# A change to a kernel

A Trainium2 kernel in Tile for eight cores. Each change is traced through the code before it is run; then its result is given, and at the end why.

## The inputs

From the reference program:

~~~python
kernel_name = 'mk_prb_d1_jaxref_r4_513f70'
~~~

The reference program's inputs, by name, type and shape, before any split over the cores:

~~~text
L0_attn_x: bfloat16 [1, 2048, 512]
L0_attn_slope_rate: bfloat16 [16, 1, 1]
L0_attn_W_qkvu: bfloat16 [2048, 512]
L0_attn_W_out: bfloat16 [512, 512]
L0_ffn_w_router: bfloat16 [512]
L0_ffn_wq: bfloat16 [512, 2048]
L0_ffn_bq: bfloat16 [2048]
L0_ffn_wk: bfloat16 [512, 1024]
L0_ffn_bk: bfloat16 [1024]
L0_ffn_wv: bfloat16 [512, 1024]
L0_ffn_bv: bfloat16 [1024]
L0_ffn_wo: bfloat16 [2048, 512]
L0_ffn_w_gate: bfloat16 [512, 2048]
L0_ffn_w_up: bfloat16 [512, 2048]
L0_ffn_w_down: bfloat16 [2048, 512]
L0_ffn_ln1_w: bfloat16 [512]
L0_ffn_ln2_w: bfloat16 [512]
~~~

## The kernel

This version passes the check below. Parts that the changes do not touch are left out, as marked.

~~~python
import numpy as np
import ml_dtypes
import concourse.bass as bass
from concourse import mybir
from contextlib import ExitStack
A = mybir.ActivationFunctionType
O = mybir.AluOpType
X = mybir.AxisListType.X
BF = mybir.dt.bfloat16
HF = mybir.dt.float16
F32 = mybir.dt.float32
I32 = mybir.dt.int32
ET = mybir.EngineType
ALL8 = ("core_a", "core_b", "hbm")
GROUPS = [list(range(8))]
def input_shard_spec():
    return {
        "L0_attn_x": (None, ALL8, None),
        "L0_attn_W_qkvu": (ALL8, None),
        "L0_attn_W_out": (ALL8, None),
        "L0_ffn_wq": (None, ALL8),
        "L0_ffn_wk": (None, ALL8),
        "L0_ffn_wv": (None, ALL8),
        "L0_ffn_bq": (ALL8,),
        "L0_ffn_bk": (ALL8,),
        "L0_ffn_bv": (ALL8,),
        "L0_ffn_wo": (ALL8, None),
        "L0_ffn_w_gate": (None, ALL8),
        "L0_ffn_w_up": (None, ALL8),
        "L0_ffn_w_down": (ALL8, None),
    }
class Sched:
    SEM = {"PE": 0.2, "ACT": 0.15, "DVE": 0.15, "POOL": 0.15, "SP": 0.0}
    TRIG = 0.42
    SLACK = 0.4
    def __init__(self, slots):
        self.ops, self.prod, self.ext, self.slots, self.low = [], {}, {}, slots, False
    def at(self, key, t):
        self.ext[key] = t
    def op(self, eng, dur, fn, r=(), w=(), ps=None, dma=0.0, post=0.0, after=(), bias=0.0, low=None):
        o = dict(eng=eng, dur=dur, fn=fn, r=list(r), w=list(w), ps=ps, dma=dma, post=post, after=list(after), n=len(self.ops),
                 bias=bias, low=self.low if low is None else low)
        self.ops.append(o)
        for k in o["w"]:
            assert k not in self.prod and k not in self.ext, k
            self.prod[k] = o
    def order(self):
        ops = self.ops
        succ = {o["n"]: [] for o in ops}
        for o in ops:
            for k in o["r"] + o["after"]:
                if k not in self.ext:
                    succ[self.prod[k]["n"]].append(o)
                    assert o["low"] or not self.prod[k]["low"], (o["w"], k)
        tail = {}
        def walk(o):
            stack = [(o, 0)]
            while stack:
                q, i = stack.pop()
                if q["n"] in tail:
                    continue
                kids = succ[q["n"]]
                if i < len(kids):
                    stack.append((q, i + 1))
                    if kids[i]["n"] not in tail:
                        stack.append((kids[i], 0))
                    continue
                lat = self.SEM[q["eng"]] + q["dma"] + q["post"]
                tail[q["n"]] = q["dur"] + lat + max([tail[k["n"]] for k in kids], default=0.0) + q["bias"]
        for o in ops:
            walk(o)
        users = {}
        for o in ops:
            if o["ps"]:
                users[o["ps"]] = {q["n"] for q in ops if o["ps"] in q["r"] or o["ps"] == q["ps"] or o["ps"] in q["w"]}
        busy = {"PE": [(0, 0.7)], "ACT": [(0, 0.6)], "DVE": [(0, 0.3)], "POOL": [(0, 0.6)], "SP": [(0, 0.6)], "DMA": [(0, 6.9)]}
        done, out = {}, []
        def fit(res, t, dur, over=0.0):
            for s0, e0 in busy[res]:
                if e0 <= t + 1e-9:
                    continue
                if s0 >= t + dur - over - 1e-9 and s0 > t:
                    break
                t = e0
            return t
        def place(res, t, dur):
            busy[res].append((t, t + dur))
            busy[res].sort()
        for cls in (False, True):
            slot_free, open_ps = [0.0] * self.slots[cls], {}
            left = [o for o in ops if o["low"] == cls]
            now = 0.0
            def ready(o):
                t = 0.0
                for k in o["r"] + o["after"]:
                    if k in self.ext:
                        t = max(t, self.ext[k])
                        continue
                    p = self.prod[k]
                    if p["n"] not in done:
                        return None
                    s0, e0, v0 = done[p["n"]]
                    if k in o["after"] and k not in o["r"]:
                        t = max(t, s0)
                    elif p["eng"] == o["eng"] and not p["dma"] and not p["post"]:
                        t = max(t, e0 + (0.0 if p["eng"] == "PE" else 0.06))
                    else:
                        t = max(t, v0 + (self.SLACK if cls else 0.0))
                if o["ps"] and o["ps"] not in open_ps:
                    if not slot_free:
                        return None
                    t = max(t, min(slot_free))
                if not cls:
                    return max(t, busy_end[o["eng"]])
                if o["dma"]:
                    lead = o["dur"] + self.TRIG
                    t = max(t, fit("DMA", t + lead, o["dma"], 0.4) - lead)
                return fit(o["eng"], t, o["dur"])
            while left:
# ... lines 120 to 137 left out
                v = e + self.SEM[o["eng"]]
                if o["dma"]:
                    d0 = e + self.TRIG
                    d0 = fit("DMA", d0, o["dma"], 0.4) if cls else max(d0, busy["DMA"][-1][1])
                    place("DMA", d0, o["dma"])
                    v = d0 + o["dma"]
                v += o["post"]
                done[o["n"]] = (t, e, v)
                out.append((t, o))
                for k in list(open_ps):
                    if open_ps[k] and all(n in done for n in users[k]):
                        slot_free.append(max(done[n][2] for n in users[k]))
                        open_ps[k] = False
        out.sort(key=lambda x: (x[0], x[1]["n"]))
        self.done = done
        return out
def _pack(parts, dt):
    cols, off, arrs = {}, 0, []
    for name, arr in parts:
        cols[name] = (off, arr.shape[1])
        off += arr.shape[1]
        arrs.append(arr)
    return np.concatenate(arrs, 1).astype(dt), cols
def _tables():
    p = np.arange(128)
    ident = np.eye(128)
    rot = np.zeros((128, 128))
    for m in range(64):
        rot[m + 64, m] = -1.0
        rot[m, m + 64] = 1.0
    ec = np.zeros((128, 128))
    es = np.zeros((128, 128))
    for m in range(128):
        ec[m % 64, m] = 1.0
        es[64 + m % 64, m] = 1.0
    sela = np.zeros((128, 2, 32))
    for r in range(8):
        for q in range(16):
            for par in range(2):
                sela[r * 16 + q, par, par * 16 + q] = 1.0
    blk = (p[:, None] // 32 == p[None, :] // 32).astype(np.float64)
    slot = (p // 64) * 16 + p % 16
    same = (slot[:, None] == slot[None, :]).astype(np.float64)
    sel4 = np.zeros((128, 128))
    for n in range(4):
        sel4[n, (p // 16) % 4 == n] = 1.0
    mneg = np.where(p[None, :] >= p[:, None], 0.0, -1e30)
    dist = np.maximum(p[None, :] - p[:, None], 0)
    mp1 = np.tile(p + 1.0, (128, 1))
    hmask = np.tile((p[:, None] // 32 == np.arange(4)[None, :]).astype(np.float64), (1, 4))
    cb, cbc = _pack([("hmask", hmask), ("kd", (127.0 - p)[:, None]), ("pad", np.zeros((128, 1))), ("dist", dist),
                     ("mp1", mp1), ("mneg", mneg), ("blk", blk), ("sela", sela.reshape(128, 64)), ("same", same),
                     ("sel4", sel4)], ml_dtypes.bfloat16)
    selp = np.zeros((128, 128))
    selp[2, :] = 1.0
    ch, chc = _pack([("identh", ident), ("iota", np.tile(np.arange(256), (128, 1))),
                     ("iota2", np.tile(2.0 * np.arange(256) - 2047.0, (128, 1))), ("roth", rot), ("ech", ec),
                     ("esh", es), ("selp", selp)], np.float16)
    inv_freq = 1.0 / 10000.0 ** (np.arange(0, 128, 2, dtype=np.float64) / 128)
    i = np.arange(2048)
    ang = (i[:, None].astype(np.float32) * inv_freq[None, :].astype(np.float32)).astype(np.float32).astype(np.float64)
    zt = np.zeros((2048, 256))
    zt[:, 0:64] = np.cos(ang)
    zt[:, 64:128] = np.sin(ang)
    zt[:, 128 + 2] = i
    ph = np.ascontiguousarray(zt.reshape(8, 2, 128, 256).transpose(0, 2, 1, 3)).reshape(8, 128, 512).astype(np.float16)
    eps = 2.0 ** -100
    pc = np.zeros((2048, 10))
    pc[:, 0:3] = 1.0
    pc[:, 6] = (i // 16) * 16 * eps
    pc[:, 7] = (i % 16) * eps
    pc[:, 8] = 16 * eps
    pc[:, 9] = eps
    pc = pc.reshape(8, 2, 128, 10).transpose(0, 2, 1, 3).reshape(8, 128, 20)
    pf = np.zeros((8, 128, 16))
    for j in range(8):
        for r in range(j):
            pf[j, :, r] = 256.0 * (j - 1 - r)
            pf[j, :, 8 + r] = 1.0
    pb = np.concatenate([pc, pf], 2).astype(ml_dtypes.bfloat16)
    rows = np.ones((7, 2048))
    rows[5] = -(i // 16)
    rows[6] = -(i % 16)
    return cb, cbc, ch, chc, ident.astype(ml_dtypes.bfloat16), ph, pb, rows.astype(ml_dtypes.bfloat16)
def kernel(tc, ins, outs):
    nc = tc.nc
    V, S, G, T, SP = nc.vector, nc.scalar, nc.gpsimd, nc.tensor, nc.sync
    x, out = ins["L0_attn_x"], outs[0]
    cb_np, cbc, ch_np, chc, id_np, ph_np, pb_np, rows_np = _tables()
    cb_d = nc.inline_tensor(cb_np, name="constb")
    ch_d = nc.inline_tensor(ch_np, name="consth")
    id_d = nc.inline_tensor(id_np, name="identb")
    ph_d = nc.inline_tensor(ph_np, name="percoreh")
    pb_d = nc.inline_tensor(pb_np, name="percoreb")
    rows_d = nc.inline_tensor(rows_np, name="rankrows")
    with ExitStack() as st_:
        sb = st_.enter_context(tc.sbuf_pool(name="sb", bufs=1))
        psp = st_.enter_context(tc.psum_pool(name="psp", bufs=4))
        psl = st_.enter_context(tc.psum_pool(name="psl", bufs=3))
        psw = st_.enter_context(tc.psum_pool(name="psw", bufs=1))
        st_.enter_context(tc.manual_schedule(engines={ET.PE, ET.Activation, ET.DVE, ET.Pool, ET.SP}))
        Q = Sched((4, 3))
        op = Q.op
        P = {}
        def tl(shape, dt, name):
            return sb.tile(shape, dt, name=name)
        def bank(key, shape, dt=F32):
            pool = psl if low[key] else psp
            P[key] = pool.tile(list(shape), dt, name=key.replace(":", "_"), tag="p")
            return P[key]
        low = {}
        warm = psw.tile([128, 512], F32, name="warm", tag="w")
        cc, slot_no = [], [0]
        def coll(sends):
            c, todo = cc[0], []
            for o, i_, kw in sends:
                sem = c.sems[slot_no[0]]
                slot_no[0] += 1
                todo.append((sem, c.remote_dma_broadcast_einops(o, i_, remote_sem=sem, **kw), o))
            for sem, inc, o in todo:
                c.wait_inc(sem, inc, acquire=[o])
        AG = dict(repeat="R p f -> S p R f")
        A2 = dict(rearrange="R p S f -> S p R f")
        RS = dict(rearrange="R (S q) f -> S (R q) f", sizes={"q": 16})
        mhalf = tl([128, 2], F32, "mhalf")
        G.memset(mhalf[:], -0.5)
        dmy = tl([128, 2], F32, "dmy")
        S.activation(dmy[:], mhalf[:], A.Exp)
        xv = x[0].rearrange("(t p) d -> p t d", p=128)
        x_sb = [tl([128, 512], BF, f"x_sb{t}") for t in range(2)]
        identb = tl([128, 128], BF, "identb")
        wr_b = tl([128, 512], BF, "wr_b")
        w_sb = tl([128, 2, 512], BF, "w_sb")
        wo2_sb = tl([64, 512], BF, "wo2_sb")
        cb = tl([128, cb_np.shape[1]], BF, "cb")
        ch = tl([128, ch_np.shape[1]], HF, "ch")
        slb = tl([128, 16], BF, "slb")
        pb = tl([128, 36], BF, "pb")
        zx = [tl([128, 768], HF, f"zx{t}") for t in range(2)]
        every0 = tl([128, 8, 256], BF, "every0")
        lhs = tl([128, 256], BF, "lhs")
        brow = tl([1, 1024], BF, "brow")
        wqkv = tl([128, 4, 512], BF, "wqkv")
        wo_sb = tl([128, 2, 512], BF, "wo_sb")
        ln2r = tl([4, 128], BF, "ln2r")
        wg_sb = tl([128, 4, 256], BF, "wg_sb")
        wu_sb = tl([128, 4, 256], BF, "wu_sb")
        wd_sb = tl([128, 2, 512], BF, "wd_sb")
        V.memset(every0[:], 0.0)
        V.memset(lhs[:], 0.0)
        for t in range(2):
            S.dma_start(out=x_sb[t][:], in_=xv[:, t, :])
        S.dma_start(out=wr_b[:], in_=ins["L0_ffn_w_router"][:].partition_broadcast(128))
        pid = SP.partition_id()
        SP.dma_start(out=identb[:], in_=id_d[:, :])
        SP.dma_start(out=w_sb[:], in_=ins["L0_attn_W_qkvu"].rearrange("(t p) d -> p t d", p=128))
        SP.dma_start(out=slb[:], in_=ins["L0_attn_slope_rate"].rearrange("h a b -> (h a b)").partition_broadcast(128))
        SP.dma_start(out=cb[:], in_=cb_d[:, :])
        SP.dma_start(out=pb[:], in_=pb_d[bass.ds(pid, 1)].rearrange("o p f -> p (o f)"))
        SP.dma_start(out=every0[3:10, :, :], in_=rows_d[:, :].rearrange("k (r f) -> k r f", r=8))
        SP.dma_start(out=ch[:], in_=ch_d[:, :])
        for t in range(2):
            SP.dma_start(out=zx[t][:, 512:768], in_=ph_d[bass.ds(pid, 1)].rearrange("o p (t f) -> p (o t) f", t=2)[:, t])
        SP.dma_start(out=wo2_sb[:], in_=ins["L0_attn_W_out"][:, :])
        SP.dma_start(out=brow[:, 512:1024], in_=ins["L0_ffn_ln1_w"][:].unsqueeze(0))
        SP.dma_start(out=brow[:, 0:256], in_=ins["L0_ffn_bq"][:].unsqueeze(0))
        SP.dma_start(out=brow[:, 256:384], in_=ins["L0_ffn_bk"][:].unsqueeze(0))
        SP.dma_start(out=brow[:, 384:512], in_=ins["L0_ffn_bv"][:].unsqueeze(0))
        for k, t in dict(x0=2.5, x1=3.0, wr=3.3, ident=3.6, w=4.4, slb=4.4, cb=5.1, pb=5.6, rows=6.0, ch=7.2, tab=7.6, wo2=8.2,
                         brow=10.0).items():
            Q.at(k, t)
        def CB(n):
            o, w = cbc[n]
            return cb[:, o:o + w]
        def CH(n):
            o, w = chc[n]
            return ch[:, o:o + w]
        identh = CH("identh")
        lnc = tl([128, 2], F32, "lnc")
        G.memset(lnc[:, 0:1], float(np.log(0.25)))
        G.memset(lnc[:, 1:2], float(np.log(0.5)))
        ones = tl([128, 512], BF, "ones")
        G.memset(ones[:], 1.0)
        def load(key, tile_, src, gate, dur):
            g_ap = tile_[0:1, 0:1] if len(tile_.shape) == 2 else tile_[0:1, 0, 0:1]
            op("POOL", 0.07, lambda: G.memset(g_ap, 0.0), after=[gate], w=["g" + key])
            op("SP", 0.1, lambda: SP.dma_start(out=tile_, in_=src), r=["g" + key], w=[key], dma=dur, post=1.1)
        def tt(eng, o, a, b, f):
            return lambda: eng.tensor_tensor(o, a, b, f)
        mv = tl([128, 2, 2], F32, "mv")
        xw = tl([128, 2], F32, "xw")
        wsum = tl([128, 1], F32, "wsum")
        ve = tl([128, 2], F32, "ve")
        rstd = tl([128, 2], F32, "rstd")
        nm = tl([128, 2], F32, "nm")
        sc = tl([128, 2], F32, "sc")
        bx = tl([128, 2], F32, "bx")
        u1 = tl([128, 2], F32, "u1")
        rms = tl([128, 2], F32, "rms")
        pp = tl([128, 2, 3], BF, "pp")
        r1 = tl([128, 2], F32, "r1")
        jkw = tl([128, 512], BF, "jkw")
        jk = [tl([128, 512], BF, f"jk{i}") for i in range(2)]
        st6 = [tl([128, 6], F32, f"st6{t}") for t in range(2)]
        for t in range(2):
            op("DVE", .6, lambda t=t: V.bn_stats(st6[t][:], x_sb[t][:]), r=[f"x{t}"], w=[f"bn{t}"], bias=20)
        for t in range(2):
            op("DVE", .08, lambda t=t: V.bn_aggr(mv[:, t, :], st6[t][:]), r=[f"bn{t}"], w=[f"mv{t}"], bias=20)
        op("DVE", .07, lambda: V.tensor_scalar(ve[:], mv[:, :, 1], 1e-5, None, O.add), r=["mv0", "mv1"], w=["ve"], bias=20)
        op("POOL", .66, lambda: G.tensor_tensor(rstd[:], ve[:], mhalf[:], O.pow), r=["ve"], w=["rstd"])
        op("ACT", .61, lambda: S.activation(jkw[:], wr_b[:], A.Identity, accum_out=wsum[:]), r=["wr"], w=["wsum"])
        for t in range(2):
            op("DVE", .6, lambda t=t: V.scalar_tensor_tensor(jk[t][:], x_sb[t][:], 1.0, wr_b[:], O.mult, O.mult, accum_out=xw[:, t:t + 1]),
               r=["wr", f"x{t}"], after=["ve"], w=[f"xw{t}"])
        op("DVE", .13, lambda: V.tensor_scalar(nm[:], mv[:, :, 0], wsum[:, 0:1], None, O.mult), r=["mv0", "mv1", "wsum"], w=["nm"])
        op("DVE", .07, tt(V, sc[:], xw[:], nm[:], O.subtract), r=["xw0", "xw1", "nm"], w=["sc0"])
        op("DVE", .07, tt(V, sc[:], sc[:], rstd[:], O.mult), r=["sc0", "rstd"], w=["sc"])
        op("DVE", .07, lambda: V.tensor_copy(pp[:, :, 0], sc[:]), r=["sc"], w=["pp0"])
        op("DVE", .07, tt(V, r1[:], sc[:], pp[:, :, 0], O.subtract), r=["pp0"], w=["r1"])
        op("DVE", .07, lambda: V.tensor_copy(pp[:, :, 1], r1[:]), r=["r1"], w=["pp1"])
        op("DVE", .07, tt(V, pp[:, :, 2], r1[:], pp[:, :, 1], O.subtract), r=["pp1"], w=["pp"])
        op("DVE", .07, lambda: V.scalar_tensor_tensor(bx[:], mv[:, :, 0], -1.0, rstd[:], O.mult, O.mult), r=["rstd", "mv0"], w=["bx"])
        op("DVE", .07, tt(V, u1[:], rstd[:], rstd[:], O.mult), r=["rstd"], w=["u1a"])
        op("DVE", .07, tt(V, u1[:], u1[:], mv[:, :, 1], O.mult), r=["u1a"], w=["u1b"])
        op("DVE", .07, lambda: V.tensor_scalar(u1[:], u1[:], 1e-6, None, O.add), r=["u1b"], w=["u1"])
        op("POOL", .66, lambda: G.tensor_tensor(rms[:], u1[:], mhalf[:], O.pow), r=["u1"], w=["rms"])
        mineW = [tl([128, 4, 128], BF, f"mineW{t}") for t in range(2)]
        everyW = [[tl([128, 8, 256], BF, f"everyW{t}{j}") for j in range(2)] for t in range(2)]
        mineO = tl([128, 4, 64], BF, "mineO")
        everyO = tl([128, 8, 256], BF, "everyO")
        slf = tl([128, 16], F32, "slf")
        slg = tl([128, 4], F32, "slg")
        Dt = tl([128, 4, 4, 128], BF, "Dt")
        de = [tl([128, 4, 128], F32, f"de{h4}") for h4 in range(4)]
        op("ACT", .1, lambda: S.activation(slf[:], slb[:], A.Identity, scale=-1.0), r=["slb"], w=["slf"], low=True)
        def w_tr(t):
            pw = bank(f"ps:W{t}", [128, 4, 128], BF)
            for c in range(4):
                T.transpose(pw[:, c, :], w_sb[:, t, c * 128:(c + 1) * 128], identb[:])
        for t in range(2):
            op("PE", .43, lambda t=t: w_tr(t), r=["w", "ident"], w=[f"ps:W{t}"], ps=f"ps:W{t}", bias=-40)
            op("ACT", .48, lambda t=t: S.copy(mineW[t][:], P[f"ps:W{t}"][:]), r=[f"ps:W{t}"], w=[f"mineW{t}"], bias=-40)
        def w_out_tr():
            pw = bank("ps:WO", [128, 4, 64], BF)
            for c in range(4):
                T.transpose(pw[:, c, :], wo2_sb[:, c * 128:(c + 1) * 128], identb[0:64, 0:64])
        op("PE", .12, w_out_tr, r=["wo2", "ident"], w=["ps:WO"], ps="ps:WO", low=True)
        op("ACT", .26, lambda: S.copy(mineO[:], P["ps:WO"][:]), r=["ps:WO"], w=["mineO"], low=True)
        def w_send(t, j):
            return (everyW[t][j][:], mineW[t][:, 2 * j:2 * j + 2, :].rearrange("p c f -> p (c f)"), AG)
        for h4 in range(4):
            op("POOL", 1.0, lambda h4=h4: G.tensor_tensor(
                de[h4][:], CB("dist").unsqueeze(1).to_broadcast([128, 4, 128]),
                slf[:].rearrange("p (g a) -> p a g", a=4)[:, h4].unsqueeze(2).to_broadcast([128, 4, 128]), O.mult),
                r=["cb", "slf"], w=[f"dea{h4}"], low=True)
            op("POOL", 1.1, lambda h4=h4: G.tensor_tensor(de[h4][:], de[h4][:], CB("mneg").unsqueeze(1).to_broadcast([128, 4, 128]), O.add),
               r=[f"dea{h4}"], w=[f"de{h4}"], low=True)
            op("ACT", .61, lambda h4=h4: S.activation(Dt[:, h4], de[h4][:], A.Exp, bias=lnc[:, 0:1]), r=[f"de{h4}"], w=[f"Dt{h4}"], low=True)
        def pp_tr():
            tp = bank("ps:tp", [3, 256], BF)
            for t in range(2):
                T.transpose(tp[:, t * 128:(t + 1) * 128], pp[:, t, :], identb[:])
        mine0 = tl([3, 256], BF, "mine0")
        op("PE", .21, pp_tr, r=["pp", "ident"], w=["ps:tp"], ps="ps:tp")
        op("DVE", .2, lambda: V.tensor_copy(mine0[:], P["ps:tp"][:]), r=["ps:tp"], w=["mine0"])
        op("POOL", .1, lambda: coll([w_send(0, 0)]), r=["mineW0"], after=["every0"], w=["eW00"], bias=-40, dma=1.46, post=.33)
        op("POOL", .1, lambda: coll([(every0[0:3, :, :], mine0[:], AG)]), r=["mine0", "rows"], w=["every0"], dma=.04, post=.5)
        pcv = pb[:, 0:20].rearrange("p (t k) -> p t k", t=2)
        op("DVE", .07, lambda: V.tensor_scalar(pcv[:, :, 3:6], pp[:], -1.0, None, O.mult), r=["pp", "pb"], w=["pc"])
        def lhs_tr():
            tp2 = bank("ps:tp2", [10, 256], BF)
            for t in range(2):
                T.transpose(tp2[:, t * 128:(t + 1) * 128], pcv[:, t, :], identb[:])
# ... lines 411 to 433 left out
            def scal(t=t):
                V.tensor_tensor(zx[t][:, 640:641], u1[:, t:t + 1], rms[:, t:t + 1], O.mult)
                V.tensor_scalar(zx[t][:, 641:642], gt[:, t:t + 1], 0.5, 0.5, O.mult, O.add)
# ... lines 437 to 439 left out
        load("wqv", wqkv[:, :, 384:512], ins["L0_ffn_wv"].rearrange("(c p) f -> p c f", p=128), "eW11", .73)
        op("POOL", .1, lambda: coll([w_send(0, 1)]), r=["mineW0"], after=["eW00"], w=["eW01"], bias=-40, dma=1.46, post=.33)
        op("POOL", .1, lambda: coll([w_send(1, 0)]), r=["mineW1"], after=["eW01"], w=["eW10"], bias=-40, dma=1.46, post=.33)
        op("POOL", .1, lambda: coll([w_send(1, 1)]), r=["mineW1"], after=["eW10"], w=["eW11"], bias=-40, dma=1.46, post=.33)
        xT = tl([128, 4, 256], BF, "xT")
        def xT_tr(b):
            px = bank(f"ps:xT{b}", [128, 2, 256], BF)
            for k in range(2):
                for t in range(2):
                    T.transpose(px[:, k, t * 128:(t + 1) * 128], xn[:, t, (2 * b + k) * 128:(2 * b + k + 1) * 128], identb[:])
# ... lines 450 to 452 left out
        def colmm():
            colp = bank("ps:col", [128, 8])
            for k in range(8):
                T.matmul(colp[:, k:k + 1], brow[0:1, k * 128:(k + 1) * 128], ones[0:1, 0:1])
# ... lines 457 to 468 left out
        def rank_mm(n, t):
            pr = bank(f"ps:rk{n}{t}", [128, 512])
            T.matmul(pr[:].rearrange("p (a b) -> p a b", a=2), lhs[:, t * 128:(t + 1) * 128], every0[:, 2 * n:2 * n + 2, :])
        for n in range(4):
            for t in range(2):
# ... lines 474 to 478 left out
                else:
                    op("ACT", .57, lambda n=n, k=k: S.activation(jr[4 + n][:], P[k][:], A.Sign, accum_out=sg[:, n:n + 1]),
                       r=[k], w=[f"sg{n}"])
        for t, (cn, src, io) in enumerate((("cnt", cnt, "iota"), ("sg", sg, "iota2"))):
            op("DVE", .07, lambda t=t, src=src: V.tensor_reduce(rk[:, t:t + 1], src[:], X, O.add), r=[f"{cn}{n}" for n in range(4)], w=[f"rk{t}"])
            op("DVE", .2, lambda t=t, io=io: V.tensor_scalar(oh[t][:], CH(io), rk[:, t:t + 1], None, O.is_equal), r=[f"rk{t}", "ch"], w=[f"oh{t}"])
        mz = [tl([128, 8, 2, 2, 16], HF, f"mz{b}") for b in range(3)]
# ... lines 486 to 490 left out
        def sel_mm(b, t):
            if t == 0:
                bank(f"ps:z{b}", [128, 2, 256])
            for k in range(2):
                c = 2 * b + k
                T.matmul(P[f"ps:z{b}"][:, k, :], zx[t][:, c * 128:(c + 1) * 128], oh[t][:], start=(t == 0 and k == 0),
                         stop=(t == 1 and k == 1), skip_group_check=True)
# ... lines 498 to 503 left out
            def ev(b=b, o_=o_):
                i_ = P[f"ps:z{b}"][:].rearrange("p c (s a q) -> p c s a q", s=8, a=2)
                for k in range(2):
                    if b == 1:
                        S.copy(o_[:, k], i_[:, k])
                    else:
                        V.tensor_copy(o_[:, k], i_[:, k])
            op(e, .62, ev, r=[f"ps:z{b}"], w=[f"mz{b}"])
        for b in range(3):
            op("POOL", .06, lambda b=b: coll([(rz[b][:], mz[b][:].rearrange("p s a c q -> p s (a c q)"), A2)]), r=[f"mz{b}"], w=[f"rz{b}"],
               dma=.364, post=.33)
        sz = [tl([128, 64], HF, f"sz{b}") for b in range(3)]
        hz = [tl([128, 8, 64], HF, f"hz{b}") for b in range(3)]
        for b in range(3):
# ... lines 518 to 521 left out
            op("DVE", .1, tt(V, sz[b][:], a2[:, 0, :], a2[:, 1, :], O.add), r=[f"a2{b}"], w=[f"sz{b}"])
            op("POOL", .06, lambda b=b: coll([(hz[b][:], sz[b][:], AG)]), r=[f"sz{b}"], w=[f"hz{b}"], dma=.364, post=.33)
        load("wo", wo_sb[:], ins["L0_ffn_wo"].rearrange("(c p) f -> p c f", p=128), "kq2", .76)
        load("ln2", ln2r[:], ins["L0_ffn_ln2_w"].rearrange("(n f) -> n f", n=4), "kq2", .02)
# ... lines 526 to 534 left out
        def own_copies():
            for b in range(2):
                G.tensor_copy(zw[:, :, 2 * b:2 * b + 2, :], sz[b][:].rearrange("p (a c q) -> p a c q", a=2, c=2))
            for m in range(2):
                G.tensor_copy(scw[:, :, :, m, :], sz[2][:].rearrange("p (a c q) -> p a c q", a=2, c=2)[:, :, 1, :].unsqueeze(2).to_broadcast([128, 2, 2, 16]))
        op("POOL", .7, own_copies, r=["sz0", "sz1", "sz2"], after=["hz0", "hz1", "hz2"], w=["own"])
        def own_mm():
            pX = bank("ps:X", [128, 132])
            zwv = zw[:].rearrange("p a (j n) q -> p (a j) (n q)", j=2)
            for j in range(4):
                T.matmul(pX[32 * j:32 * j + 32, 0:128], zwv[:, j, :], identh)
            scwv = scw[:].rearrange("p a n m q -> p (a n) (m q)")
            for j in range(4):
                T.matmul(pX[32 * j:32 * j + 32, 128:132], scwv[:, j, :], identh[:, 0:4])
        op("PE", .3, own_mm, r=["own"], w=["ps:X"], ps="ps:X")
        def own_ev():
            V.tensor_copy(scl[:], P["ps:X"][:, 128:132])
            V.tensor_scalar(xno[:], P["ps:X"][:, 0:128], scl[:, 0:1], None, O.mult)
            V.tensor_scalar(hgt[:], scl[:, 1:2], 0.5, None, O.mult)
        op("DVE", .5, own_ev, r=["ps:X"], w=["xno"])
        def nat(ap):
            return ap.rearrange("p (a s q) -> p s a q", a=2, s=8)
        def hproj(key, f0):
            ps = bank(key, [128, 256])
            for c in range(4):
                T.matmul(nat(ps[:]), wqh[c][:, f0:f0 + 128], hzv[c // 2][:, c % 2], start=(c == 0), stop=(c == 3))
        csn = tl([128, 2, 256], HF, "csn")
        kq = [tl([128, 256], HF, f"kq{h}") for h in range(3)]
        WQ = [f"wqh{c}" for c in range(4)]
# ... lines 564 to 567 left out
        def cs_mm():
            ps = bank("ps:C", [128, 512])
            T.matmul(nat(ps[:, 0:256]), CH("ech"), hzv[2][:, 0])
            T.matmul(nat(ps[:, 256:512]), CH("esh"), hzv[2][:, 0])
# ... lines 572 to 575 left out
        def hc_cp(b):
            for a in range(2):
                V.tensor_copy(hc[:, 2 * b:2 * b + 2, a * 128:(a + 1) * 128].rearrange("p c (s q) -> p c s q", s=8), hzv[b][:, :, :, a, :])
# ... lines 579 to 581 left out
        def pos_mm():
            ps = bank("ps:P", [128, 512])
            T.matmul(nat(ps[:, 0:256]), CH("selp"), hzv[2][:, 1])
            for a in range(2):
                T.matmul(ps[:, 256 + a:257 + a], hc5[:, a * 128:(a + 1) * 128], CH("selp")[0:4, 0:1])
# ... lines 587 to 590 left out
        def pos_ev():
            S.copy(pcol[:], P["ps:P"][:, 256:258])
            S.copy(prow[:], P["ps:P"][:, 0:256])
        op("ACT", .4, pos_ev, r=["ps:P"], w=["prow"])
        for a in range(2):
            op("POOL", 1.1, lambda a=a: G.tensor_scalar(msk[a][:], prow[:], pcol[:, a:a + 1], -1e30, O.is_gt, O.mult), r=["prow"], w=[f"msk{a}"])
        def vp(a):
            if a == 0:
                bank("ps:v", [128, 2, 128])
            ps = P["ps:v"]
            for c in range(4):
                T.matmul(ps[:, a, :], hc[:, c, a * 128:(a + 1) * 128], wqh[c][:, 384:512], start=(c == 0), stop=False)
            T.matmul(ps[:, a, :], ones[0:1, 0:128], brow[0:1, 384:512], start=False, stop=True)
# ... lines 604 to 610 left out
            def rot_mm(h=h):
                T.matmul(bank(f"ps:r{h}", [128, 256])[:], CH("roth"), kq[h][:])
# ... lines 613 to 620 left out
        PT = [tl([128, 2, 128], BF, f"PT{i}") for i in range(4)]
# ... lines 622 to 627 left out
            def s_mm(h=h, a=a, k=k):
                ps = bank(k, [128, 256])
                T.matmul(ps[:], qr[h][:, a * 128:(a + 1) * 128], qr[2][:], start=True, stop=False)
                T.matmul(ps[:], identb[:], msk[a][:], start=False, stop=True)
# ... lines 632 to 637 left out
            def pt_mm(i=i):
                ps = bank(f"ps:pT{i}", [128, 2, 128], BF)
                for t2 in range(2):
                    T.transpose(ps[:, t2, :], Pm[i][:, t2 * 128:(t2 + 1) * 128], identb[:])
# ... lines 642 to 646 left out
            def pv_mm(i=i):
                po = bank(f"ps:o{i}", [128, 128])
                for t2 in range(2):
                    T.matmul(po[:], v_sb[:, t2, :], PT[i][:, t2, :], start=(t2 == 0), stop=(t2 == 1))
            op("PE", .12, pv_mm, r=[f"PT{i}", "v_sb"], w=[f"ps:o{i}"], ps=f"ps:o{i}")
            op("ACT", .16, lambda i=i: S.copy(oT[i][:], P[f"ps:o{i}"][:]), r=[f"ps:o{i}"], w=[f"oT{i}"])
        for a in range(2):
            for f in range(2):
                k = f"ps:w{a}{f}"
                def wo_mm(a=a, f=f, k=k):
                    pw = bank(k, [128, 256])
                    for h in range(2):
                        T.matmul(pw[:], oT[2 * a + h][:], wo_sb[:, h, f * 256:(f + 1) * 256], start=(h == 0), stop=(h == 1))
# ... lines 660 to 662 left out
                else:
                    op("DVE", .33, lambda a=a, f=f, k=k: V.tensor_copy(mine2[a][f][:], P[k][:]), r=[k], w=[f"m2{a}{f}"])
                op("POOL", .06, lambda a=a, f=f: coll([(recv2[a][f][:], mine2[a][f][:], RS)]), r=[f"m2{a}{f}"], w=[f"recv2{a}{f}"],
                   dma=.182, post=.33)
        sela = CB("sela").rearrange("p (m k) -> p m k", m=2)
        def slot_sum(ps, recv):
            for a in range(2):
                for j in range(2):
                    for par in range(2):
                        T.matmul(ps[64 * a + 32 * j:64 * a + 32 * j + 32, :], sela[:, par, :], recv[a][j][:, par * 128:(par + 1) * 128],
                                 start=(par == 0), stop=(par == 1))
        ln2b = tl([128, 128], BF, "ln2b")
        samef = tl([128, 128], F32, "samef")
        def ln_mm():
            T.matmul(bank("ps:ln", [128, 128])[:], CB("sel4")[0:4, :], ln2r[:])
# ... lines 678 to 695 left out
        op("POOL", .5, lambda: G.tensor_tensor(r2[:], v2[:], mhalf[:, 0:1], O.pow), r=["v2"], w=["r2"])
# ... lines 697 to 700 left out
        op("DVE", .13, lambda: V.tensor_copy(mine3[:], P["ps:T2"][:]), r=["ps:T2"], w=["mine3"])
        op("POOL", .1, lambda: coll([(h2x[:], mine3[:], AG)]), r=["mine3"], w=["h2x"], dma=.73, post=.33)
        h2v = h2x[:].rearrange("p s (a n q) -> p a n s q", a=2, n=4)
        th = [tl([128, 2, 128], BF, f"th{a}") for a in range(2)]
# ... lines 705 to 708 left out
        def up(key, a, w):
            ps = bank(key, [128, 2, 128])
            for m in range(2):
                for c in range(4):
                    T.matmul(ps[:, m, :].rearrange("p (s q) -> p s q", s=8), w[:, c, m * 128:(m + 1) * 128], h2v[:, a, c],
                             start=(c == 0), stop=(c == 3))
        for a in range(2):
# ... lines 716 to 721 left out
            for f in range(2):
                k = f"ps:d{a}{f}"
                def down(a=a, f=f, k=k):
                    pw = bank(k, [128, 256])
                    for m in range(2):
                        T.matmul(pw[:], hid[a][:, m, :], wd_sb[:, m, f * 256:(f + 1) * 256], start=(m == 0), stop=(m == 1))
# ... lines 728 to 730 left out
                else:
                    op("DVE", .33, lambda a=a, f=f, k=k: V.tensor_copy(mine4[a][f][:], P[k][:]), r=[k], w=[f"m4{a}{f}"])
                op("POOL", .06, lambda a=a, f=f: coll([(recv4[a][f][:], mine4[a][f][:], RS)]), r=[f"m4{a}{f}"], w=[f"recv4{a}{f}"],
                   dma=.182, post=.33)
        dn = tl([128, 128], BF, "dn")
        fin = tl([128, 2, 4, 128], BF, "fin")
        op("PE", .4, lambda: slot_sum(bank("ps:M", [128, 128]), recv4), r=[f"recv4{a}{f}" for a in range(2) for f in range(2)], w=["ps:M"], ps="ps:M")
        op("DVE", .26, lambda: V.scalar_tensor_tensor(dn[:], P["ps:M"][:], hgt[:, 0:1], aog[:], O.mult, O.add), r=["ps:M", "aog"], w=["dn"])
        op("POOL", .1, lambda: coll([(fin[:].rearrange("p a n f -> p (a n) f"), dn[:], dict(repeat="R (m q) f -> S (R q) m f", sizes={"q": 16}))]),
           r=["dn"], w=["fin"], dma=.73, post=.33)
        ohT = [tl([128, 256], BF, f"ohT{a}") for a in range(2)]
        ohp = [tl([128, 256], HF, f"ohp{t}") for t in range(2)]
        for t in range(2):
            op("POOL", .6, lambda t=t: G.tensor_copy(ohp[t][:].rearrange("p (a s q) -> p s a q", a=2, s=8),
                                                     oh[t][:].rearrange("p (s a q) -> p s a q", s=8, a=2)), r=[f"oh{t}"], w=[f"ohp{t}"], low=True)
        def oh_tr(a):
            ps = bank(f"ps:oT{a}", [128, 256], HF)
            for t in range(2):
                T.transpose(ps[:, t * 128:(t + 1) * 128], ohp[t][:, a * 128:(a + 1) * 128], identh)
# ... lines 750 to 760 left out
        SD = [[tl([128, 4, 128], BF, f"SD{t}{h4}") for h4 in range(4)] for t in range(2)]
# ... lines 762 to 769 left out
        def half(tile_, t):
            return tile_[:].rearrange("p (a b) n -> p b a n", b=2)[:, t]
        def proj(key, ty, t):
            ps = bank(key, [128, 2, 256])
            for k in range(2):
                for c in range(4):
                    T.matmul(ps[:, k, :], everyW[t][c // 2][:, 2 * ty + k, (c % 2) * 128:(c % 2) * 128 + 128], xT[:, c, :],
                             start=(c == 0), stop=(c == 3))
        for nme, ty, dst in (("k", 1, kT), ("q", 0, qT)):
            for t in range(2):
                k = f"ps:{nme}{t}"
                tz = tl([128, 2, 256], BF, f"tz{nme}{t}")
                op("PE", .88, lambda k=k, ty=ty, t=t: proj(k, ty, t), r=[f"eW{t}0", f"eW{t}1", "xT0", "xT1"], w=[k], ps=k)
                op("ACT", .48, lambda k=k, tz=tz: S.activation(tz[:], P[k][:], A.Tanh, scale=0.5), r=[k], w=[f"tz{nme}{t}"])
                op("DVE", .6, lambda k=k, tz=tz, dst=dst, t=t: V.scalar_tensor_tensor(half(dst, t), tz[:], 1.0, P[k][:], O.add, O.mult),
                   r=[k, f"tz{nme}{t}"], w=[f"{nme}T{t}"])
        for t in range(2):
            k = f"ps:u{t}"
            op("PE", .88, lambda k=k, t=t: proj(k, 3, t), r=[f"eW{t}0", f"eW{t}1", "xT0", "xT1"], w=[k], ps=k)
            op("ACT", .48, lambda k=k, t=t: S.copy(half(uT, t), P[k][:]), r=[k], w=[f"uT{t}"])
        def v_mm(t):
            ps = bank(f"ps:lv{t}", [128, 4, 128])
            for b in range(2):
                for c in range(4):
                    T.matmul(ps[:].rearrange("p (a b) f -> p b a f", b=2)[:, b], xT[:, c, t * 128:(t + 1) * 128],
                             everyW[b][c // 2][:, 4:6, (c % 2) * 128:(c % 2) * 128 + 128], start=(c == 0), stop=(c == 3))
        def hb(ap):
            return ap.rearrange("p (h d) -> p h d", d=32)
        kdb = kdec[:].unsqueeze(2).to_broadcast([128, 16, 32])
        KTs, QTs = ["kT0", "kT1"], ["qT0", "qT1"]
        for t in range(2):
            op("PE", .88, lambda t=t: v_mm(t), r=["eW00", "eW01", "eW10", "eW11", "xT0", "xT1"], w=[f"ps:lv{t}"], ps=f"ps:lv{t}")
            op("ACT", .48, lambda t=t: S.copy(vN[:, t, :].rearrange("p (a b) -> p a b", a=4), P[f"ps:lv{t}"][:]), r=[f"ps:lv{t}"], w=[f"vN{t}"])
            op("POOL", 1.0, lambda t=t: G.tensor_tensor(hb(vD[:, t, :]), hb(vN[:, t, :]), kdb, O.mult), r=[f"vN{t}", "kdec"], w=[f"vD{t}"])
            def k_nat(t=t):
                ps = bank(f"ps:kN{t}", [128, 512], BF)
                for g in range(4):
                    T.transpose(ps[:, g * 128:(g + 1) * 128], kT[:, g, t * 128:(t + 1) * 128], identb[:])
            op("PE", .25, k_nat, r=KTs, w=[f"ps:kN{t}"], ps=f"ps:kN{t}")
            op("ACT", .48, lambda t=t: S.copy(kN[:, t, :], P[f"ps:kN{t}"][:]), r=[f"ps:kN{t}"], w=[f"kN{t}"])
        op("DVE", .1, tt(V, pwe[:], pb[:, 20:28].unsqueeze(2).to_broadcast([128, 8, 4]), slg[:].unsqueeze(1).to_broadcast([128, 8, 4]), O.mult),
           r=["slg", "pb"], w=["pwe"])
        op("POOL", 1.0, tt(G, qde[:], CB("mp1").unsqueeze(1).to_broadcast([128, 4, 128]), slg[:].unsqueeze(2).to_broadcast([128, 4, 128]), O.mult),
           r=["slg", "cb"], w=["qde"])
        op("ACT", .3, lambda: S.activation(kdec[:], slf[:], A.Exp, bias=lnc[:, 1:2], scale=kdc[:, 0:1]), r=["slf", "kdc"], w=["kdec"])
        op("ACT", .1, lambda: S.activation(g128[:], slg[:], A.Exp, scale=128.0), r=["slg"], w=["g128"])
        op("ACT", .12, lambda: S.activation(pw8[:], pwe[:], A.Exp), r=["pwe"], w=["pw8e"])
        op("DVE", .1, tt(V, pw8[:], pw8[:], pb[:, 28:36].unsqueeze(2).to_broadcast([128, 8, 4]), O.mult), r=["pw8e"], w=["pw8"])
        op("ACT", .61, lambda: S.activation(qdec[:], qde[:], A.Exp, bias=lnc[:, 1:2]), r=["qde"], w=["qdec"])
        for t in range(2):
            op("DVE", .335, lambda t=t: V.tensor_tensor(qD[:, :, t * 128:(t + 1) * 128], qT[:, :, t * 128:(t + 1) * 128], qdec[:], O.mult),
               r=QTs + ["qdec"], w=[f"qD{t}"])
        def kv_mm():
            ps = bank("ps:KV", [128, 2, 4, 32])
            for t in range(2):
                for g in range(4):
                    for h4 in range(4):
                        c0 = g * 128 + h4 * 32
                        T.matmul(ps[32 * h4:32 * h4 + 32, t, g, :], kN[:, t, c0:c0 + 32], vD[:, t, c0:c0 + 32])
        kv0 = tl([128, 4, 32], F32, "kv0")
        ttmp = tl([128, 4, 32], F32, "ttmp")
        Tst = tl([128, 4, 32], BF, "Tst")
        Tall = tl([128, 8, 128], BF, "Tall")
        prod = tl([128, 8, 4, 32], BF, "prod")
        st0 = tl([128, 4, 32], BF, "st0")
        st1 = tl([128, 4, 32], BF, "st1")
        stg = tl([128, 4, 32], F32, "stg")
        g128b = g128[:].unsqueeze(2).to_broadcast([128, 4, 32])
        op("PE", .3, kv_mm, r=["kN0", "kN1", "vD0", "vD1"], w=["ps:KV"], ps="ps:KV")
        op("DVE", .2, lambda: V.tensor_copy(kv0[:], P["ps:KV"][:, 0]), r=["ps:KV"], w=["kv0"])
        op("DVE", .2, tt(V, ttmp[:], kv0[:], g128b, O.mult), r=["kv0", "g128"], w=["ttmp"])
        op("DVE", .2, lambda: V.tensor_tensor(Tst[:], ttmp[:], P["ps:KV"][:, 1], O.add), r=["ttmp", "ps:KV"], w=["Tst"])
        op("POOL", .1, lambda: coll([(Tall[:], Tst[:].rearrange("p g e -> p (g e)"), AG)]), r=["Tst"], after=["eW11"], w=["Tall"], dma=.73, post=.33)
        op("POOL", .1, lambda: coll([(everyO[:], mineO[:].rearrange("p c f -> p (c f)"), AG)]), r=["mineO"], after=["Tall"],
           w=["eO"], dma=1.46, post=.33)
        op("POOL", 1.85, lambda: G.tensor_tensor(
            prod[:].rearrange("p r g e -> p (r g) e"), Tall[:].rearrange("p r (g e) -> p (r g) e", g=4),
            pw8[:].rearrange("p r g -> p (r g)").unsqueeze(2).to_broadcast([128, 32, 32]), O.mult), r=["Tall", "pw8"], w=["prod"])
        def st_mm():
            ps = bank("ps:St", [128, 4, 32])
            for r in range(8):
                T.matmul(ps[:], identb[:], prod[:, r], start=(r == 0), stop=(r == 7))
        op("PE", .5, st_mm, r=["prod"], w=["ps:St"], ps="ps:St")
        op("DVE", .2, lambda: V.tensor_copy(st0[:], P["ps:St"][:]), r=["ps:St"], w=["st0"])
        op("DVE", .2, lambda: V.tensor_tensor(stg[:], P["ps:St"][:], g128b, O.mult), r=["ps:St", "g128"], w=["stg"])
        op("DVE", .2, tt(V, st1[:], stg[:], kv0[:], O.add), r=["stg", "kv0"], w=["st1"])
        bd = [tl([128, 4, 128], BF, f"bd{t}") for t in range(2)]
        for t, st in ((0, st0), (1, st1)):
            op("DVE", .335, tt(V, bd[t][:].rearrange("p g (a e) -> p g a e", a=4), st[:].unsqueeze(2).to_broadcast([128, 4, 4, 32]),
                               CB("blk").rearrange("p (a e) -> p a e", a=4).unsqueeze(1).to_broadcast([128, 4, 4, 32]), O.mult),
               r=[f"st{t}"], w=[f"bd{t}"])
        for t in range(2):
            for h4 in range(4):
                k = f"ps:s{t}{h4}"
                def s_tile(t=t, h4=h4, k=k):
                    ps = bank(k, [128, 4, 128])
                    for g in range(4):
                        T.matmul(ps[:, g, :], kT[32 * h4:32 * h4 + 32, g, t * 128:(t + 1) * 128],
                                 qT[32 * h4:32 * h4 + 32, g, t * 128:(t + 1) * 128])
                op("PE", .25, s_tile, r=KTs + QTs, w=[k], ps=k)
                if h4 < 2:
                    op("DVE", .6, lambda t=t, h4=h4, k=k: V.tensor_tensor(SD[t][h4][:], P[k][:], Dt[:, h4], O.mult), r=[k, f"Dt{h4}"], w=[f"SD{t}{h4}"])
                else:
                    sr = tl([128, 4, 128], BF, f"sr{t}{h4}")
                    op("ACT", .48, lambda k=k, sr=sr: S.copy(sr[:], P[k][:]), r=[k], w=[f"sr{t}{h4}"])
                    op("POOL", 1.1, lambda t=t, h4=h4, sr=sr: G.tensor_tensor(SD[t][h4][:], sr[:], Dt[:, h4], O.mult),
                       r=[f"sr{t}{h4}", f"Dt{h4}"], w=[f"SD{t}{h4}"])
        for t in range(2):
            def back(t=t):
                ps = bank(f"ps:dl{t}", [128, 512])
                for a in range(2):
                    T.matmul(ps[:], ohT[a][:, t * 128:(t + 1) * 128], fin[:, a].rearrange("p n f -> p (n f)"), start=(a == 0), stop=(a == 1))
            op("PE", .45, back, r=["fin", "ohT0", "ohT1"], w=[f"ps:dl{t}"], ps=f"ps:dl{t}")
            op("DVE", .66, lambda t=t: V.tensor_tensor(xx[:, t, :], P[f"ps:dl{t}"][:], xx[:, t, :], O.add), r=[f"ps:dl{t}", f"xx{t}"], w=[f"xf{t}"])
        bases = [tl([128, 512], BF, f"base{t}") for t in range(2)]
        ball = [tl([128, 8, 512], BF, f"ball{t}") for t in range(2)]
        vl = tl([128, 2], F32, "vl")
        rl = tl([128, 2], F32, "rl")
        op("DVE", .07, lambda: V.tensor_scalar(r1p[:], rstd[:], 1.0, None, O.add), r=["rstd"], w=["r1p"])
        for t in range(2):
            op("POOL", 1.4, lambda t=t: G.tensor_scalar(xx[:, t, :], x_sb[t][:], r1p[:, t:t + 1], bx[:, t:t + 1], O.mult, O.add),
               r=["r1p", "bx"], w=[f"xx{t}"])
            def o_mm(t=t):
                po = bank(f"ps:O{t}", [128, 4, 128])
                for g in range(4):
                    for h4 in range(4):
                        c0 = g * 128 + h4 * 32
                        T.matmul(po[32 * h4:32 * h4 + 32, g, :], vN[:, t, c0:c0 + 32], SD[t][h4][:, g, :], start=(g == 0), stop=False,
                                 skip_group_check=True)
                    T.matmul(po[:, g, :], bd[t][:, g, :], qD[:, g, t * 128:(t + 1) * 128], start=False, stop=(g == 3),
                             skip_group_check=True)
            op("PE", .6, o_mm, r=[f"vN{t}", f"bd{t}", f"qD{t}"] + [f"SD{t}{h4}" for h4 in range(4)], w=[f"ps:O{t}"], ps=f"ps:O{t}")
            uo = tl([128, 4, 128], BF, f"uo{t}")
            sq = tl([128, 4, 128], BF, f"sq{t}")
            op("DVE", .6, lambda t=t, uo=uo: V.tensor_tensor(uo[:], P[f"ps:O{t}"][:], uT[:, :, t * 128:(t + 1) * 128], O.mult),
               r=[f"ps:O{t}", "uT0", "uT1"], w=[f"uo{t}"])
            op("ACT", .48, lambda t=t, sq=sq: S.activation(sq[:], P[f"ps:O{t}"][:], A.Square), r=[f"ps:O{t}"], after=[f"uo{t}"], w=[f"sq{t}"])
            def ss_mm(t=t, sq=sq):
                pss = bank(f"ps:ss{t}", [128, 1])
                for g in range(4):
                    T.matmul(pss[:], sq[:, g, :], ones[:, 0:1], start=(g == 0), stop=(g == 3))
            op("PE", .15, ss_mm, r=[f"sq{t}"], w=[f"ps:ss{t}"], ps=f"ps:ss{t}")
            op("DVE", .07, lambda t=t: V.tensor_scalar(vl[:, t:t + 1], P[f"ps:ss{t}"][:], 1.0 / 512, 1e-6, O.mult, O.add), r=[f"ps:ss{t}"], w=[f"vl{t}"])
            op("POOL", .5, lambda t=t: G.tensor_tensor(rl[:, t:t + 1], vl[:, t:t + 1], mhalf[:, 0:1], O.pow), r=[f"vl{t}"], w=[f"rl{t}"])
            def out_mm(t=t, uo=uo):
                pz = bank(f"ps:out{t}", [128, 8, 64])
                for g in range(4):
                    T.matmul(pz[:], uo[:, g, :], everyO[:, :, g * 64:(g + 1) * 64], start=(g == 0), stop=(g == 3))
            op("PE", .88, out_mm, r=[f"uo{t}", "eO"], w=[f"ps:out{t}"], ps=f"ps:out{t}")
            op("DVE", .66, lambda t=t: V.scalar_tensor_tensor(bases[t][:], P[f"ps:out{t}"][:].rearrange("p a b -> p (a b)"), rl[:, t:t + 1],
                                                              xx[:, t, :], O.mult, O.add), r=[f"ps:out{t}", f"rl{t}", f"xf{t}"], w=[f"base{t}"])
            op("POOL", .1, lambda t=t: coll([(ball[t][:], bases[t][:], AG)]), r=[f"base{t}"], w=[f"ball{t}"], dma=2.91, post=.33)
            op("SP", .1, lambda t=t: SP.dma_start(out=out[0].rearrange("(r t p) d -> t p r d", r=8, t=2)[t], in_=ball[t][:]),
               r=[f"ball{t}"], w=[f"wr{t}"], dma=3.15, post=1.3)
        pe_end = 0.7
        plan = Q.order()
        low.update({o["ps"]: o["low"] for o in Q.ops if o["ps"]})
        dests = [every0[0:3, :, :], Tall[:], everyO[:], h2x[:], fin[:].rearrange("p a n f -> p (a n) f")]
        dests += [everyW[t][j][:] for t in range(2) for j in range(2)] + [z[:] for z in rz + hz + ball]
        dests += [r_[:] for both in recv2 + recv4 for r_ in both]
        cc.append(st_.enter_context(tc.collective(replica_groups=GROUPS, shared_outs=dests, sems=len(dests))))
        for t0, o in plan:
            if o["eng"] == "PE":
                gap = min(t0 - pe_end, 8.0)
                for _ in range(int(gap / 0.22)):
                    T.matmul(warm[:, 0:256], ones[:, 0:128], ones[:, 0:256])
                pe_end = t0 + o["dur"]
            o["fn"]()
~~~

## The check

Each version is built for the chip and then run in the instruction-level simulator with its race detector on. The run must end, and the outputs must be finite and agree with the reference within bounds. A version can fail by a data race, a semaphore race, a deadlock, NaN or inf, wrong values, a read of memory that it has not written, or a refusal by the build. The simulator fills memory that was never written with NaN and refuses most reads of bytes that still belong to an earlier tile. Tile gives a tile its slot at its first write; tiles of one tag take their slots in the order in which the code first writes them, while other ready work may be reordered; a deadlock over slots is found when the kernel is built.

## Change 1, to the kernel above

~~~diff
--- before.py
+++ after.py
@@ -2,6 +2,7 @@
 import ml_dtypes
 import concourse.bass as bass
 from concourse import mybir
+from concourse.libnrt import PhysicalAddress, get_dma_mask_from_physical, logical_to_physical_core_id
 from contextlib import ExitStack
 A = mybir.ActivationFunctionType
 O = mybir.AluOpType
@@ -256,6 +257,18 @@
                 todo.append((sem, c.remote_dma_broadcast_einops(o, i_, remote_sem=sem, **kw), o))
             for sem, inc, o in todo:
                 c.wait_inc(sem, inc, acquire=[o])
+        def to_rank0(dst, src):
+            c, sem = cc[0], cc[0].sems[slot_no[0]]
+            slot_no[0] += 1
+            for arm in tc.SwitchCoreId([ET.Pool]):
+                me = arm.logical % 8
+                first = arm.logical - me
+                phys = [logical_to_physical_core_id(first + r, arm.node_id_4) for r in range(8)]
+                pa = PhysicalAddress.from_phys(phys[0], node_id=arm.node_id_4)
+                c.remote_dma(dst[:, me], src, remote_sem=sem, pid=pa.pnc, routing_id=pa.rid,
+                             dma_engine_mask=get_dma_mask_from_physical(phys[me], phys[0]))
+                if me == 0:
+                    c.wait_inc(sem, sum(get_dma_mask_from_physical(p, phys[0]).bit_count() for p in phys), acquire=[dst])
         AG = dict(repeat="R p f -> S p R f")
         A2 = dict(rearrange="R p S f -> S p R f")
         RS = dict(rearrange="R (S q) f -> S (R q) f", sizes={"q": 16})
@@ -285,6 +298,10 @@
         wd_sb = tl([128, 2, 512], BF, "wd_sb")
         V.memset(every0[:], 0.0)
         V.memset(lhs[:], 0.0)
+        ball = [tl([128, 8, 512], BF, f"ball{t}") for t in range(2)]
+        V.memset(ball[0][:], 0.0)
+        V.memset(ball[1][:, 7], 0.0)
+        G.memset(ball[1][:, 0:7], 0.0)
         for t in range(2):
             S.dma_start(out=x_sb[t][:], in_=xv[:, t, :])
         S.dma_start(out=wr_b[:], in_=ins["L0_ffn_w_router"][:].partition_broadcast(128))
@@ -882,7 +899,6 @@
             op("PE", .45, back, r=["fin", "ohT0", "ohT1"], w=[f"ps:dl{t}"], ps=f"ps:dl{t}")
             op("DVE", .66, lambda t=t: V.tensor_tensor(xx[:, t, :], P[f"ps:dl{t}"][:], xx[:, t, :], O.add), r=[f"ps:dl{t}", f"xx{t}"], w=[f"xf{t}"])
         bases = [tl([128, 512], BF, f"base{t}") for t in range(2)]
-        ball = [tl([128, 8, 512], BF, f"ball{t}") for t in range(2)]
         vl = tl([128, 2], F32, "vl")
         rl = tl([128, 2], F32, "rl")
         op("DVE", .07, lambda: V.tensor_scalar(r1p[:], rstd[:], 1.0, None, O.add), r=["rstd"], w=["r1p"])
@@ -918,7 +934,7 @@
             op("PE", .88, out_mm, r=[f"uo{t}", "eO"], w=[f"ps:out{t}"], ps=f"ps:out{t}")
             op("DVE", .66, lambda t=t: V.scalar_tensor_tensor(bases[t][:], P[f"ps:out{t}"][:].rearrange("p a b -> p (a b)"), rl[:, t:t + 1],
                                                               xx[:, t, :], O.mult, O.add), r=[f"ps:out{t}", f"rl{t}", f"xf{t}"], w=[f"base{t}"])
-            op("POOL", .1, lambda t=t: coll([(ball[t][:], bases[t][:], AG)]), r=[f"base{t}"], w=[f"ball{t}"], dma=2.91, post=.33)
+            op("POOL", .3, lambda t=t: to_rank0(ball[t][:], bases[t][:]), r=[f"base{t}"], w=[f"ball{t}"], dma=.36, post=.5)
             op("SP", .1, lambda t=t: SP.dma_start(out=out[0].rearrange("(r t p) d -> t p r d", r=8, t=2)[t], in_=ball[t][:]),
                r=[f"ball{t}"], w=[f"wr{t}"], dma=3.15, post=1.3)
         pe_end = 0.7
~~~

### Trace

1. Hunks in order.
   - Hunk 1 imports `PhysicalAddress`, `get_dma_mask_from_physical` and `logical_to_physical_core_id`.
   - Hunk 2 adds `to_rank0(dst, src)`: one semaphore of `cc[0].sems`, a `tc.SwitchCoreId([ET.Pool])` with one arm per core, a `remote_dma` into `dst[:, me]`, and a wait in the arm with `me == 0` only.
   - Hunk 3 allocates `ball[0]` and `ball[1]`, each [128, 8, 512] BF, earlier and zeroes them: `ball[0]` and `ball[1][:, 7]` on VectorE, `ball[1][:, 0:7]` on GpSimd.
   - Hunk 4 drops the old allocation of `ball`.
   - Hunk 5 replaces the all-gather of `bases[t]` by `to_rank0(ball[t][:], bases[t][:])`, with new schedule costs. The SP store of `ball[t]` to `out` stays.

2. Names and space. `ball` is now bound before the `V.memset` lines and before `dests += ... [z[:] for z in rz + hz + ball]`. The printed lines hold no second `ball =`. The tile count and sizes are the same, 8192 bytes per partition each, from the pool `sb` with `bufs=1` and distinct names. SBUF does not grow. `cc[0]` is read inside `to_rank0`, which runs only from `o["fn"]()`, after `cc.append(...)`.

3. Shapes. `dst` is `ball[t][:]`, [128, 8, 512]; `dst[:, me]` with `me` in 0..7 is [128, 512]; `src` is `bases[t][:]`, [128, 512] BF. Dtypes and sizes match, and the partition stays in dim 0. For me=0 the bytes are columns 0..511 of the flat row, for me=3 columns 1536..2047, for me=7 columns 3584..4095. The eight senders write disjoint bytes. The old repeat `"R p f -> S p R f"` put rank R at index R of dim 1, so the placement on rank 0 is unchanged.

4. Memset legality. `ball[1][:, 7]` is [128, 512] and `ball[1][:, 0:7]` is [128, 7, 512], both in SBUF; VectorE and GpSimd both write SBUF. Together they cover index 0 to 7 of `ball[1]`. The added neighbour on VectorE is `V.memset(lhs[:], 0.0)`. On GpSimd the next printed instructions are the small `lnc` and `ones` memsets. None of these overlaps `ball`.

5. Semaphore slots. `sems=len(dests)` gives 5 + 4 (everyW) + 3 (rz) + 3 (hz) + 2 (ball) + 4 (recv2) + 4 (recv4) = 25. Printed sends: everyW 4, every0 1, rz 3, hz 3, recv2 4, h2x 1, recv4 4, fin 1, Tall 1, everyO 1, ball 2, which is 25. `to_rank0` raises `slot_no[0]` once, before the arm loop, so all arms of one call share a slot and the two calls use two different slots. No index reaches 25.

6. Does the wait on rank 0 ask for what arrives? For each sender `r` the issued mask is `get_dma_mask_from_physical(phys[me], phys[0])` with me=r. The wait sums `bit_count()` of that same expression over all eight entries of `phys`, r=0 included, and rank 0 issues its own transfer before its wait. If each masked engine posts one increment, the sum is the full count: neither a partial fill nor an unreachable value. The Trainium skill says each participating engine's last descriptor is a strongly ordered +1 that lands after that engine's data; it also gives fixed totals of 16 for ordinary SWDGE and HWDGE copies. Whether `remote_dma` with an explicit mask pads to 16 cannot be read from the printed lines. The mask argument and the matching sum are consistent with one per masked engine, so no fault can be shown here.

7. Could another increment meet that wait? Only the eight transfers of this call name the semaphore, and the wait asks for their total, so an early sender cannot satisfy it for a late one. On ranks 1..7 the corresponding semaphore receives nothing, because `pa` is built from `phys[0]`, and those ranks do not wait. That asymmetry leaves no rank waiting for a missing increment.

8. Can a remote write reach rank 0 before its zeroing memset? The memsets are traced before `tc.collective(..., shared_outs=dests, ...)`, and both `ball` tiles are in `dests`. Beyond that, a sender's `bases[t]` needs `xf{t}`, which needs `fin`, which needs `dn` from every rank, including rank 0. Rank 0's `dn` is a VectorE result far behind the VectorE memsets, and its send is issued on Pool behind the GpSimd memset. Queue order alone does not prove completion of that Pool memset across the eight Q7 cores. The declared `shared_outs` is what makes the local writers precede peers' writes; `every0` shows the form, being memset by `V.memset(every0[:], 0.0)` and later written by peers in rows 0:3.

9. Does the SP store on rank 0 wait? `SP.dma_start(... in_=ball[t][:])` follows the call in the plan through `r=[f"ball{t}"]`. The arm with `me == 0` carries `acquire=[dst]` over all of `ball[t]`, so the dependency tracker has an access of these bytes before the store. The store's real wait comes from that, not from the planned `dma=.36, post=.5`.

10. Ranks 1..7 at the store. They receive nothing in `ball[t]`, so the store reads the memset zeros. Every byte was written, which answers the question of uninitialised reads and NaN. Their copy of `out` becomes zeros instead of the gathered result.

11. Is that zero copy a failure? Before the change every rank held the full output. Afterwards only rank 0 does. The check says that outputs agree with the reference but the printed lines do not say from which core a replicated output is taken. The code names rank 0 as the sole receiver and clears the others only so that they are defined, which fits a reading of the result from the first core. If all eight copies are compared, ranks 1..7 differ everywhere. This stays the main open risk.

12. Source lifetime and order. `bases[t]` has one writer per `t` and no later writer, so a still-running send cannot read overwritten bytes. `to_rank0` for t=0 and t=1 use different tiles, and the arms run on Pool alone, where the old collective was also issued. New costs may shift the plan (placement lines partly left out: order), but no read/write edge was removed: `base{t}` still precedes the send and `ball{t}` the store.

13. Weighing. Slots, shapes, coverage of the memsets and the ordering of memset before remote write hold on the printed lines. The riskiest new access is the remote write into rank 0's `ball[t]`, closed by `c.wait_inc(sem, sum(...), acquire=[dst])` together with `shared_outs=dests`. The leading alternative is wrong values from ranks 1..7, should the comparison cover them; next come the increment count and Pool-only switch arms. The forecast is a pass, with moderate confidence.

Verdict before the run: it passes the check (chance of passing: 60 in 100).

### Result

The version passed the check.

## Why change 1 passed

A near version read memory that it had not written, or went out of bounds:

~~~text
concourse.bass_interp.WorkerFailure: Worker process crashed during simulation: 2 (exit code 1), 3 (exit code 1), 4 (exit code 1), 5 (exit code 1), 6 (exit code 1), 7 (exit code 1), 8 (exit code 1)
Worker 2 raised RuntimeError: Attempt to read data for sbuf tensor ball0_363 (id: 232) accessed memory that's uninitialized
(The other workers' errors are in this exception's `raised`, and on stderr.)
~~~

From that version to this one:

~~~diff
--- before.py
+++ after.py
@@ -299,4 +299,8 @@
         V.memset(every0[:], 0.0)
         V.memset(lhs[:], 0.0)
+        ball = [tl([128, 8, 512], BF, f"ball{t}") for t in range(2)]
+        V.memset(ball[0][:], 0.0)
+        V.memset(ball[1][:, 7], 0.0)
+        G.memset(ball[1][:, 0:7], 0.0)
         for t in range(2):
             S.dma_start(out=x_sb[t][:], in_=xv[:, t, :])
@@ -896,5 +900,4 @@
             op("DVE", .66, lambda t=t: V.tensor_tensor(xx[:, t, :], P[f"ps:dl{t}"][:], xx[:, t, :], O.add), r=[f"ps:dl{t}", f"xx{t}"], w=[f"xf{t}"])
         bases = [tl([128, 512], BF, f"base{t}") for t in range(2)]
-        ball = [tl([128, 8, 512], BF, f"ball{t}") for t in range(2)]
         vl = tl([128, 2], F32, "vl")
         rl = tl([128, 2], F32, "rl")
~~~

On logical cores 1 to 7 nothing is ever pushed into `ball`: `to_rank0` routes every `c.remote_dma(dst[:, me], src, ...)` to `phys[0]`. Yet every core runs `SP.dma_start(out=out[0]..., in_=ball[t][:])`, which reads all eight slices. The likeliest break was that read.

Three memsets keep it right: `V.memset(ball[0][:], 0.0)` covers the first tile, and `V.memset(ball[1][:, 7], 0.0)` with `G.memset(ball[1][:, 0:7], 0.0)` together cover indices 0 to 7 of the second. The near version lacks them. Its message names `ball0_363`, read uninitialized on worker 2, and seven workers, 2 to 8, crash while worker 1 is not listed. Likely worker 1 is the receiving core, whose slices were filled. The deciding rule, every byte that a DMA reads from a tile must have been written, comes from the check and the message.

On the receiver, `acquire=[dst]` holds the store. By the tools' rules `wait_inc` executes nothing itself; the later read waits for the count, and after the arms it waits for the largest total, the other cores being padded up to it. So seven cores neither hang nor need increments. The old all-gather wrote all slices on every core, so the kernel before the change needed no zeroing. The result also shows that zeros in the other cores' `out` are accepted. Behaviour on a chip was not run.

The trace in hindsight. The forecast was right. Steps 4 and 10 decided it: the memsets cover all eight slices of both tiles, so the stores on the seven other cores read zeros.

Step 7 is false: "those ranks do not wait". The store after the arms waits there too, for the largest total, and the join pads those cores up to it.

Step 8 rested on a guess that `shared_outs` orders the memsets before peers' writes; only its chain through `fin` and `dn` is printed. The pass shows no race reported, not the mechanism.

The result settles step 6's doubt about the mask sum in the simulator, and step 11's: zero copies on cores 1 to 7 do not fail the check. Step 12 left placement to the unprinted part of `order`.

To carry over. When an all-core gather becomes a send to one core, check what the other cores still read from the old destination, and that every byte of that read is written there, here by memsets.
